# A change to a kernel

A Trainium2 kernel in raw Bass. Each change is traced through the code before it is run; then its result is given, and at the end why.

## The inputs

From the reference program:

~~~python
kernel_name = 'mk_seq_postln_d1_jaxref_r8_45a0e1'
~~~

The reference program's inputs, by name, type and shape:

~~~text
L0_attn_x: float32 [2, 1024, 128]
L0_attn_w_qkv: float32 [128, 384]
L0_attn_q_scale: float32 [8]
L0_attn_k_scale: float32 [8]
L0_attn_w_proj: float32 [128, 128]
L0_attn_b_proj: float32 [128]
L0_ffn_w1_w: float32 [512, 128]
L0_ffn_w1_s: float32 [512]
L0_ffn_w2_w: float32 [512, 128]
L0_ffn_w2_s: float32 [512]
L0_ffn_h1_w: float32 [512, 512]
L0_ffn_h1_s: float32 [512]
L0_ffn_h2_w: float32 [512, 512]
L0_ffn_h2_s: float32 [512]
L0_ffn_w3_w: float32 [128, 512]
L0_ffn_w3_s: float32 [128]
~~~

## The kernel

This version passes the check below. Parts that the changes do not touch are left out, as marked.

~~~python
from contextlib import ExitStack
import numpy as np
import concourse.bass as bass
from concourse import mybir
F32 = mybir.dt.float32
F32R = mybir.dt.float32r
BF16 = mybir.dt.bfloat16
I32 = mybir.dt.int32
ALU = mybir.AluOpType
ACT = mybir.ActivationFunctionType
AX = mybir.AxisListType
P = 128
BATCH, SEQ, DIM = 2, 1024, 128
HEADS, HD = 16, 8
TOK = BATCH * SEQ
HID = 512
CH = 512
NCH = TOK // CH
TILES = CH // P
HG = 4
NG = HEADS // HG
KT = SEQ // P
STEPS = NG * KT
BLOCKS = CH // 32
PARTS = 2
QROWS = PARTS * PARTS * HD
MPARTS = 3
HM = HID // P
# ... lines 29 to 35 stand in the diff
C_Q, C_QS, C_K, C_KS = 17, 18, 19, 20
C_QLOW, C_KLOW = 21, 22
NCOL = 23
C_S2H = NCOL
# ... lines 40 to 51 left out
GELU_TILES = (((0,), (1,), (2,), (3,)), ((0, 1), (2, 3)))
ACTS = HM + len(GELU_TILES[0]) + len(GELU_TILES[1])
HELD_STEPS = (2, 14, 18, 19, 20, 22, 25, 29)
SPLIT_SLOTS = ((42, 42, 42, 43), (52, 52, 54, 55))
# ... lines 56 to 78 stand in the diff
            return ctx.enter_context(nc.sbuf_tensor(name, shape, dt))
        def sem(name):
            return ctx.enter_context(nc.semaphore(name))
# ... lines 82 to 84 left out
        xT = sb("xT", [P, TOK], F32)
        xb = sb("xb", [P, NCH * TILES, P], F32)
        wq = sb("wq", [P, 5 * P], F32)
# ... lines 88 to 93 stand in the diff
        ident = sb("ident", [P, P], F32)
        bias_b = sb("bias_b", [P, P], F32)
        wp = sb("wp", [P, P], F32)
        srow = sb("srow", [1, 2 * HD], F32)
# ... lines 98 to 101 left out
        mhalf = sb("mhalf", [P, TILES], F32)
        warm = sb("warm", [P, CH], BF16)
        ones_k = sb("ones_k", [P, P], BF16)
        ka = sb("ka", [P, 2, SEQ], F32R)
# ... lines 106 to 108 left out
        v_all = sb("v_all", [P, BATCH, NG, KT, HG, VW], F32)
# ... lines 110 to 129 left out
        x_lo = sb("x_lo", [P, CH], F32R)
        g_hi = sb("g_hi", [P, HM, CH], F32R)
        g_lo = sb("g_lo", [P, HM, CH], F32R)
        h1_raw, h2_raw = ffn[:, 0:STAGE], sb("h2_raw", [P, STAGE], F32)
        w_raw = ffn[:, 0:H1 + HM * P]
        prep = probs[:].rearrange("p a h q -> p (a h q)")
        sq_k, rinv_k, rot_k, sq_q, rinv_q, rot_q, sq_k1 = (prep[:, i * CH:(i + 1) * CH] for i in range(7))
        held = [ffn[:, STAGE + i * CH:STAGE + (i + 1) * CH] for i in range(8)]
        h_k, h_q, h_k1, rinv_k1, rot_k1 = held[0:5]
        late_sets = (held[5:8], held[2:5])
        MT = HG * TILES
        spread = r1[:].rearrange("p t c -> p (t c)")
        neg_max, max_res, max_parts = spread[:, 0:MT], spread[:, MT:2 * MT], spread[:, 2 * MT:5 * MT]
        max_padded = spread[:, 2 * MT:2 * MT + P]
        max_row = spread[0:MPARTS * MT, 2 * P:2 * P + P // 2].bitcast(BF16)
# ... lines 145 to 154 stand in the diff
        in_res = sem("in_res")
        in_h1 = sem("in_h1")
        in_h2 = sem("in_h2")
        in_w123 = sem("in_w123")
        consts = sem("consts")
        v_ones = sem("v_ones")
# ... lines 161 to 164 left out
        qk_proj = sem("qk_proj")
        v_proj = sem("v_proj")
        sq_done = sem("sq_done")
        late_sq = sem("late_square_done")
        var_ready = sem("var_ready")
        ln_done = sem("ln_done")
        rinv_done = sem("rinv_done")
        rot_done = sem("rot_done")
        direct = sem("direct_rows_written")
        parts_done = sem("parts_done")
        v_evac = sem("v_evac")
# ... lines 176 to 181 left out
        exp_done = sem("exp_done")
        pv_done = sem("pv_done")
        o_copied = sem("o_copied")
        mix_ready = sem("mix_ready")
        mix_free = sem("mix_free")
# ... lines 187 to 227 left out
        HT = TILES // 2
        HC = CH // 2
        def parts_of(t, at):
            return parts[:, t % 2].rearrange("p a (i q) -> p i a q", i=2)[:, at]
# ... lines 232 to 248 stand in the diff
            sp.dma_start(bias_b[:], bias).then_inc(in_res, 16)
            sp.dma_start(wp[:], w_proj).then_inc(in_res, 16)
            sp.dma_start(xb[:], x_n.rearrange("(t p) c -> p t c", p=P)).then_inc(in_res, 16)
            def stored_rows(k_tiles, q_tiles):
                for t in k_tiles:
                    sp.wait_ge(k_out[t], STORED)
                for t in q_tiles:
                    sp.wait_ge(q_out[t], STORED)
            def load_rows(dst, scr, g, t0, count, signal):
                sp.dma_start(dst.bitcast(F32), strips(scr, g)[:, :, bass.ds(t0, count)]).then_inc(signal, 16)
            def load_group(c, g, shifted=False, values=True, free=True):
                slot = g % 2
                if free:
                    sp.wait_ge(pv_done, (4 * c + g - 1) * KT)
# ... lines 263 to 265 left out
                if shifted:
                    for j in range(HG):
                        sp.dma_start(qm[32 * j:32 * j + MPARTS, slot], m_scr[:, HG * g + j, bass.ds(c * CH, CH)]).then_inc(shift_in[slot], 16)
                if values:
                    vw = KT * HG * VW
                    sp.dma_start(va[:, slot].rearrange("p k h v -> p (k h v)"),
                                 v_all[:].rearrange("p b g k h v -> p (b g k h v)")[:, bass.ds(b * NG * vw + g * vw, vw)]).then_inc(aug_in[slot], 16)
            def maxima(n, c, g):
                sp.wait_ge(max_split, n + 1)
                load_rows(ka[:, 0], k_scr, g, c // 2 * SEQ, SEQ, max_in)
                load_rows(qa[:, 0], q_scr, g, c * CH, CH, max_in)
                sp.wait_ge(max_rows, n + 1)
                for i in range(MPARTS):
                    sp.dma_start(m_scr[i, bass.ds(HG * g, HG), bass.ds(c * CH, CH)],
                                 max_row[i * MT:(i + 1) * MT, :]).then_inc(max_stored, 16)
            sp.wait_ge(bound_flag, 1)
            wide = sp.value_load(flags_i[0:1, 0:1], min_val=0, max_val=1)
            with sp.If(wide == 1):
                stored_rows((0, 1), (0,))
                sp.wait_ge(direct, 7)
# ... lines 286 to 294 stand in the diff
                sp.wait_ge(qk_ready, 2 * STEPS)
                with sp.Fori(1, NCH) as c:
                    with sp.Fori(0, NG) as g:
                        maxima(NG * c + g, c, g)
                sp.wait_ge(max_stored, 16 * MPARTS * NG * NCH)
                sp.wait_ge(v_evac, 4)
                with sp.Fori(1, NCH) as c:
                    for g in range(NG):
                        load_group(c, g, shifted=True)
            with sp.If(wide == 0):
                sp.wait_ge(v_evac, 2)
# ... lines 306 to 313 left out
                sp.wait_ge(v_evac, 4)
# ... lines 315 to 317 left out
            for hf in range(2):
                sp.wait_ge(last_y, hf + 1)
                t0 = (NCH - 1) * TILES + hf * HT
                sp.dma_start(out.rearrange("(t p) c -> p t c", p=P)[:, t0:t0 + HT, :], yo[:, hf * HT:(hf + 1) * HT, :]).then_inc(last_stored, 16)
            sp.wait_ge(last_stored, 32)
        @block.gpsimd
        def _(pool):
            pool.memset(v_all[:], 1.0).then_inc(v_ones, 1)
# ... lines 326 to 328 left out
            def stage(dst, src, blocks, signal):
                pool.dma_start(dst.rearrange("p (k o) -> p k o", k=blocks), src.rearrange("(k p) o -> p k o", p=P)).then_inc(signal, 16)
            def store(n, t, at):
                rows = (k_scr, q_scr)[at][:, t * CH:(t + 1) * CH].rearrange("(r b a) t -> r b a t", b=PARTS, a=PARTS)
                for i in range(PARTS):
                    pool.wait_ge(parts_done, PARTS * n + i + 1)
                    pool.dma_start((rows[:, i, :, :], rows[:, :, i, :])[at],
                                 parts_of(t, at)[:, i:i + 1, :].bitcast(F32).to_broadcast([P, PARTS, CH])).then_inc((k_out, q_out)[at][t], 16)
            pool.wait_ge(qk_proj, 4)
# ... lines 338 to 354 left out
            def finish(c):
# ... lines 356 to 358 left out
                pool.dma_start(out.rearrange("(t p) c -> p t c", p=P)[:, bass.ds(c * TILES, TILES), :], yo).then_inc(stored, 16)
                pool.wait_ge(stored, 16 * (c + 1))
                pool.nop().then_inc(yo_free, 1)
            pool.nop().then_inc(yo_free, 1)
            with pool.Fori(0, NCH - 1) as c:
                finish(c)
            for n in range(4):
                tiles = slice((n % 2) * HT, (n % 2 + 1) * HT)
                pool.wait_ge(last_var, n + 1)
                pool.tensor_tensor(rs[:, tiles], ve[:, tiles], mhalf[:, tiles], ALU.pow).then_inc(last_rstd, 1)
# ... lines 369 to 378 stand in the diff
                return pe.matmul(bank, mean8[:], squares, start=True, stop=True)
            def logits(c, step, pair, shifted):
                g, kt = divmod(step, KT)
                slot = g % 2
                if isinstance(c, int) and g < 2 and not shifted:
                    if pair == 0 and step in DIRECT:
                        pe.wait_ge(direct, DIRECT[step])
                elif kt == 0 and pair == 0:
                    if isinstance(c, int):
                        loads = ROWS_ONLY + LOADED * (g // 2) if shifted else LOADED
                    else:
                        loads = (ROWS_ONLY if shifted else 0) + LOADED * (2 * c + g // 2)
                    pe.wait_ge(aug_in[slot], loads)
# ... lines 392 to 398 stand in the diff
                    if shifted:
                        m_rows = slice(rows.start, rows.start + MPARTS)
                        mm = pe.matmul(s_tile(u)[:, i, :], ones_k[m_rows, :], qm[m_rows, slot, :], start=False, stop=True)
                mm.then_inc(qk_ready, 1)
            def values(c, step):
                g, kt = divmod(step, KT)
                pe.wait_ge(exp_done, 64 * c + 2 * step + 2)
                if kt == 0:
                    wait(pe, o_copied, 4 * c + g)
                for h in range(HG):
                    v = v_all[:, 0, g, kt, h, :] if isinstance(c, int) and c == 0 and g < 2 else va[:, g % 2, kt, h, :]
                    mm = pe.matmul(ps[32 * h:32 * h + VW, O_BANK, :], v, probs[:, step % 4, h, :],
                                   start=(kt == 0), stop=(kt == KT - 1))
                mm.then_inc(pv_done, 1)
            use = [0]
            def mix(base):
                n = use[0]
                use[0] += 1
                wait(pe, mix_free, base + n)
                return ps[:, MIX_BANK, :]
            def project(base, c):
                bank = mix(base)
                pe.wait_ge(attn_turned, c + 1)
                for i in range(TILES):
                    mm = pe.matmul(bank[:, i * P:(i + 1) * P], attnT[:, i * P:(i + 1) * P], wp[:], start=True, stop=True)
                mm.then_inc(mix_ready, 1)
            def x_transpose(base, c):
                bank = mix(base)
                pe.wait_ge(x1_ready, c + 1)
                for i in range(TILES):
                    mm = pe.transpose(bank[:, i * P:(i + 1) * P], x1[:, i, :], ident[:])
                mm.then_inc(mix_ready, 1)
            def w_at(col0):
                return w_hi[:, col0:col0 + P], w_lo[:, col0:col0 + P]
            def up(base, c, i, passes):
                m, w = i // 2, (W1, W2)[i % 2]
                bank = mix(base)
                pe.wait_ge(xs_ready, c + 1)
                todo = [(a, x) for a in w_at(w + m * P)[:1 + (passes > 2)] for x in (x_hi[:], x_lo[:])]
                for j, (a, x) in enumerate(todo):
                    mm = pe.matmul(bank, a, x, start=(j == 0), stop=(j == len(todo) - 1))
                mm.then_inc(mix_ready, 1)
            def from_tiles(bank, c, layer, w_of, first, passes):
                for k in range(HM):
# ... lines 443 to 445 left out
                    for i, (w, x) in enumerate(todo):
                        mm = pe.matmul(bank, w, x, start=(k == 0 and i == 0), stop=(k == HM - 1 and i == len(todo) - 1))
                mm.then_inc(mix_ready, 1)
# ... lines 449 to 452 left out
            def y_transpose(base, c):
                bank = mix(base)
                pe.wait_ge(yT_ready, c + 1)
                for i in range(TILES):
                    mm = pe.transpose(bank[:, i * P:(i + 1) * P], yT[:, i * P:(i + 1) * P], ident[:])
                mm.then_inc(mix_ready, 1)
            def ffn_at(base, c, slot, passes):
# ... lines 460 to 463 left out
                if slot in UP_SLOTS:
                    up(base, c, UP_SLOTS.index(slot), passes)
                for layer in range(2):
                    if slot in HIDDEN_SLOTS[layer]:
                        hidden(base, c, layer, HIDDEN_SLOTS[layer].index(slot), passes)
                if slot == DOWN_SLOT:
                    down(base, c, passes)
                if slot == Y_SLOT:
                    y_transpose(base, c)
            def first_task(n):
# ... lines 474 to 480 stand in the diff
                elif kind == "v":
                    mm = project_v(bank, i)
                elif kind == "var":
                    pe.wait_ge(late_sq, i + 1)
                    mm = variance(bank, late_sets[i % 2][0])
                else:
                    t, of = LATE[i]
                    pe.wait_ge(in_x[t], 16)
                    mm = proj(of + (QS if kind == "swap" else 0), bank, t)
                mm.then_inc(mix_ready, 1)
# ... lines 491 to 502 stand in the diff
                        first_task(TASK_SLOTS.index(2 * step + 1))
                assert use[0] == len(TASKS) == MIX_FIRST
            def keep_warm(count):
                for _ in range(count):
                    pe.matmul(ps[:, MIX_BANK, :], warm[:, 0:P], warm[:], start=True, stop=True)
            def chunk(c, passes, shifted):
                base = MIX_CHUNK * (c - 1) + MIX_FIRST
                use[0], given = 0, 0
                for step in range(STEPS):
                    logits(c, step, 0, shifted)
                    if passes and step in WARM_STEPS:
                        pe.wait_ge(mix_free, base + use[0])
# ... lines 515 to 524 left out
            def last_layer(done, bank0, layer, w_of, tiles, passes):
                for k in range(HM):
                    order = [(m, part) for m in range(tiles) for part in range(2)]
                    if k < HM - 1:
                        order.sort(key=lambda at: at[1])
                    for n, (m, part) in enumerate(order):
# ... lines 531 to 539 left out
                        for i, a in enumerate(w_at(w_of(k, m))[:1 + (passes > 2)]):
                            mm = pe.matmul(ps[:, bank0 + m, :], a, (g_hi, g_lo)[part][:, k, :], start=(k == 0 and part == 0 and i == 0),
                                           stop=(k == HM - 1 and part == 1 and i == (passes > 2)))
                        if k == HM - 1 and part == 1:
                            mm.then_inc(done, 1)
            def last_chunk(passes):
                c = NCH - 1
                def turned(step, bank0, src, after=(0, 0)):
                    for hf in range(2):
                        pe.wait_ge(last_given, step + hf + 1)
                        for i in range(HT):
                            mm = pe.transpose(ps[:, bank0 + hf, i * P:(i + 1) * P], src(hf * HT + i), ident[:])
                        mm.then_inc(last_ready, 1)
                        keep_warm(after[hf])
                pe.wait_ge(mix_free, MIX_CHUNK * (NCH - 1) + MIX_FIRST)
# ... lines 555 to 557 left out
                for hf in range(2):
                    pe.wait_ge(last_given, G_ATTN + hf + 1)
                    for i in range(HT):
                        mm = pe.matmul(ps[:, 4 + hf, i * P:(i + 1) * P], attnT[:, (hf * HT + i) * P:(hf * HT + i + 1) * P], wp[:],
                                       start=True, stop=True)
                    mm.then_inc(last_ready, 1)
# ... lines 564 to 566 left out
                for m in range(HM):
                    for i, w in enumerate((W1, W2)):
                        terms = [(a, x) for a in w_at(w + m * P)[:1 + (passes > 2)] for x in (x_hi[:], x_lo[:])]
                        for j, (a, x) in enumerate(terms):
                            mm = pe.matmul(ps[:, 2 * m + i, :], a, x, start=(j == 0), stop=(j == len(terms) - 1))
                        mm.then_inc(last_up, 1)
# ... lines 573 to 576 left out
            def later_chunks(passes, shifted):
                with pe.Fori(1, NCH) as c:
                    chunk(c, passes, shifted)
                    assert use[0] == MIX_CHUNK
                last_chunk(passes)
# ... lines 582 to 612 stand in the diff
                for u in range(MT):
                    h, t = divmod(u, TILES)
                    if u >= 3:
                        pe.wait_ge(max_taken, MT * n + u - 2)
                    rows = slice(32 * h, 32 * h + QROWS)
                    for i in range(2):
                        mm = pe.matmul(s_tile(u)[:, i, :], qa[rows, 0, t * P:(t + 1) * P],
                                       ka[rows, 0, i * CH:(i + 1) * CH], start=True, stop=True)
                    mm.then_inc(max_logits, 1)
                pe.wait_ge(max_split, n + 2)
                pe.transpose(ps[:, MIX_BANK, 0:P], max_padded, ident[:]).then_inc(max_turned, 1)
            with pe.If(wide == 0):
# ... lines 625 to 629 left out
                    later_chunks(2, False)
                with pe.Else():
                    later_chunks(4, False)
# ... lines 633 to 639 stand in the diff
                pe.wait_ge(ones_set, 1)
                first_chunk(True)
                pe.wait_ge(lo_flag, 1)
                pe.wait_ge(exp_done, 2 * STEPS)
                pe.wait_ge(mix_free, MIX_FIRST)
                with pe.Fori(NG, NG * NCH) as n:
                    row_maxima(n)
                pe.wait_ge(max_rows, NG * NCH)
# ... lines 648 to 686 stand in the diff
                    act.wait_ge(parts_done, PARTS * (n + 2))
                nc.scalar.activation(late_sets[n % 2][0], ps[:, MIX_BANK, :], ACT.Square).then_inc(late_sq, 1)
            def late_inverse_root(n):
                at = TASKS.index(("var", n))
                dst = late_sets[n % 2][0]
                act.wait_ge(mix_ready, at + 1)
                nc.scalar.activation(dst, ps[:, MIX_BANK, :], ACT.Ln, bias=eps_c[:]).then_inc(mix_free, 1)
                act.wait_ge(mix_free, at + 1)
                nc.scalar.activation(dst, dst, ACT.Exp, scale=-0.5).then_inc(rinv_done, 1)
            def exp(c, u):
                step, pair = divmod(u, 2)
                act.wait_ge(qk_ready, 64 * c + u + 1)
                if pair == 0:
                    wait(act, pv_done, 32 * c + step - 3)
                nc.scalar.activation(probs[:, step % 4, 2 * pair:2 * pair + 2, :], s_tile(u), ACT.Exp).then_inc(exp_done, 1)
# ... lines 702 to 704 left out
            def gelu(c, layer):
                for i, tiles in enumerate(GELU_TILES[layer]):
                    act.wait_ge(pre_ready, ACTS * c + gelu_count(layer, i))
                    cols = slice(tiles[0] * CH, (tiles[-1] + 1) * CH)
# ... lines 709 to 714 stand in the diff
                    late_inverse_root(RINV_PAIRS.index(u))
            act.preload_act_table_set("exp_and_others")
            with act.Fori(1, NCH) as c:
                for step in range(STEPS):
                    for pair in range(2):
                        exp(c, 2 * step + pair)
                    if step in GATE_STEPS:
                        gate(c - 1, GATE_STEPS.index(step))
                    if step in GELU_STEPS:
                        gelu(c - 1, GELU_STEPS.index(step))
            act.preload_act_table(ACT.Silu)
            for hf in range(2):
                act.wait_ge(last_ready, R_X + hf + 1)
                nc.scalar.copy(x_hi[:, hf * HC:(hf + 1) * HC], ps[:, hf, 0:HC]).then_inc(last_x_high, 1)
            for m in range(HM):
                act.wait_ge(last_up, 2 * m + 1)
                nc.scalar.activation(act_o[:, m * CH:(m + 1) * CH], ps[:, 2 * m, :], ACT.Silu, scale=col[:, C_S1 + m:C_S1 + m + 1]).then_inc(last_act, 1)
            act.preload_act_table(ACT.Gelu)
            for layer in range(2):
                for m in range(HM):
                    act.wait_ge(last_hidden, HM * layer + m + 1)
                    act.wait_ge(last_split, HM * layer + m + 1)
                    nc.scalar.activation(act_o[:, m * CH:(m + 1) * CH], ps[:, HM * layer + m, :], ACT.Gelu,
                                         scale=col[:, (C_H1, C_H2)[layer] + m:(C_H1, C_H2)[layer] + m + 1]).then_inc(last_act, 1)
            act.wait_ge(last_act, 3 * HM)
            for m in range(HM // 2, HM):
                nc.scalar.copy(g_hi[:, m, :], act_o[:, m * CH:(m + 1) * CH]).then_inc(last_high_act, 1)
        @block.vector
        def _(dve):
            links = [0]
            def link(ins, base):
                links[0] += 1
                ins.then_inc(chain, 1)
# ... lines 748 to 751 left out
            dve.wait_ge(in_cols, 16)
            link(nc.vector.tensor_scalar(col[:, C_Q:C_QS + 1], col[:, C_Q:C_QS + 1], HD ** -0.5, None, ALU.mult), 0)
            nc.vector.tensor_scalar(col[:, C_S2H:C_S2H + HM], col[:, C_S2:C_S2 + HM], 0.5, None, ALU.mult)
            dve.wait_ge(in_scales, 16)
            for i in range(2):
                ins = nc.vector.tensor_reduce(flags[:, i:i + 1], srow[:, i * HD:(i + 1) * HD], AX.X, ALU.max, apply_absolute_value=True)
            link(ins, 0)
# ... lines 759 to 770 stand in the diff
                dve.wait_ge(rinv_done, n)
                link(nc.vector.tensor_tensor(h, h, rinv, ALU.mult), 0)
            written = [0]
            def direct_rows(h, lo, n, g, low, dst):
                src = spread[:, 0:n]
                wait(dve, direct, written[0])
                written[0] += 1
                link(nc.vector.stream_shuffle(src, h[:, lo:lo + n], [HD * g + m // 4 for m in range(32)]), 0)
                link(nc.vector.tensor_copy(x_hi[:, 0:n], src), 0)
                nc.vector.scalar_tensor_tensor(out=dst, in0=x_hi[:, 0:n].bitcast(F32), scalar=col[:, low:low + 1], in1=src,
                                               op0=ALU.mult, op1=ALU.add).then_inc(direct, 1)
            def rows_parts(n, t, at, h):
                if t >= 2:
                    dve.wait_ge((k_out, q_out)[at][t - 2], STORED)
                dst = parts_of(t, at)
# ... lines 786 to 818 stand in the diff
                n = use[0]
                use[0] += 1
                dve.wait_ge(mix_ready, base + n + 1)
                return n
            mix_bank = ps[:, MIX_BANK, :]
            def turn_o(c, g):
                dve.wait_ge(pv_done, KT * (4 * c + g + 1))
# ... lines 826 to 838 left out
            def layer_norm(cb, src):
                for i in range(TILES):
                    ins = nc.vector.bn_stats(stats[:, i, :], src[:, i, :])
                link(ins, cb)
                nc.vector.memset(ve[:], 0.0)
                for i in range(TILES):
                    ins = nc.vector.bn_aggr(mv[:, i, :], stats[:, i, :])
                link(ins, cb)
                nc.vector.tensor_scalar(ve[:], mv[:, :, 1], EPS_LN, None, ALU.add).then_inc(var1, 1)
            def scale_rows_of(n, src, dst):
                dve.wait_ge(rstd, n)
                for i in range(TILES):
                    ins = nc.vector.tensor_scalar(dst[:, i, :], src[:, i, :], mv[:, i, 0:1], rs[:, i:i + 1],
# ... lines 852 to 868 left out
            def pre_activation(base, m, c0, signal, gated=False):
                n = mixed(base)
                a, b = (v[:, m * CH:(m + 1) * CH] for v in (pre_a, pre_b))
                if gated:
                    ins = nc.vector.scalar_tensor_tensor(out=b, in0=mix_bank, scalar=col[:, c0 + m:c0 + m + 1], in1=a,
                                                         op0=ALU.mult, op1=ALU.mult)
                else:
                    ins = nc.vector.tensor_scalar(a, mix_bank, col[:, c0 + m:c0 + m + 1], None, ALU.mult)
# ... lines 877 to 927 left out
            def late_products(n):
                h = late_sets[n % 2][1]
                mixed(0)
                t, of = LATE[n]
                dve.wait_ge(late_sq, n + 1)
                turned_by(mix_bank, of, t, h).then_inc(mix_free, 1)
            def late_swap(n):
                t, of = LATE[n]
                k = mixed(0)
                use[0] += 1
                turned_by(mix_bank, of + QS, t, late_sets[n % 2][2]).then_inc(mix_free, 1)
                dve.wait_ge(mix_free, k + 1)
            def late_sum(n):
                h, rot = late_sets[n % 2][1:]
                link(nc.vector.tensor_tensor(h, h, rot, ALU.add), 0)
# ... lines 943 to 949 stand in the diff
                k = mixed(0)
                for i in range(TILES):
                    ins = nc.vector.tensor_copy(v_all[:, t // 2, :, (t % 2) * TILES + i, :, 0:HD],
                                                mix_bank[:, i * P:(i + 1) * P].rearrange("p (g h d) -> p g h d", g=NG, h=HG))
                ins.then_inc(mix_free, 1)
                dve.wait_ge(mix_free, k + 1)
                dve.nop().then_inc(v_evac, 1)
            w_max = stats[:].rearrange("p t s -> p (t s)")
            def split_weights(raw, at, n):
                hi = w_hi[:, at:at + n]
                link(nc.vector.tensor_copy(hi, raw), 0)
                return nc.vector.tensor_tensor(w_lo[:, at:at + n], raw, hi.bitcast(F32), ALU.subtract)
            def largest_low(i, at, n):
                return nc.vector.tensor_reduce(w_max[:, i:i + 1], w_lo[:, at:at + n].bitcast(F32), AX.X, ALU.max, apply_absolute_value=True)
            def turn_group(g):
                turn_o(0, g)
# ... lines 966 to 971 stand in the diff
                turn_group(0)
                late_swap(0)
                dve.wait_ge(in_h1, 16)
# ... lines 975 to 1031 left out
            def row_maxima(n):
                for u in range(MT):
                    dve.wait_ge(max_logits, MT * n + u + 1)
                    ins = nc.vector.tensor_reduce(neg_max[:, u:u + 1], s_tile(u).rearrange("p a q -> p (a q)"), AX.X, ALU.max, negate=True)
# ... lines 1036 to 1066 left out
            def last_norm(hf, a, b):
                tiles = range(hf * HT, (hf + 1) * HT)
                link(nc.vector.tensor_tensor(half_of(r1[:].rearrange("p t c -> p (t c)"), hf), a, b, ALU.add), cb)
                for i in tiles:
                    ins = nc.vector.bn_stats(stats[:, i, :], r1[:, i, :])
                link(ins, cb)
                for i in tiles:
                    ins = nc.vector.bn_aggr(mv[:, i, :], stats[:, i, :])
                link(ins, cb)
                nc.vector.tensor_scalar(ve[:, tiles[0]:tiles[-1] + 1], mv[:, tiles[0]:tiles[-1] + 1, 1], EPS_LN, None, ALU.add).then_inc(last_var, 1)
            def last_scaled(n, hf, dst):
                dve.wait_ge(last_rstd, n + 1)
                for i in range(hf * HT, (hf + 1) * HT):
                    ins = nc.vector.tensor_scalar(dst[:, i, :], r1[:, i, :], mv[:, i, 0:1], rs[:, i:i + 1], ALU.subtract, ALU.mult)
# ... lines 1081 to 1102 left out
            for hf in range(2):
                dve.wait_ge(last_x_high, hf + 1)
                nc.vector.tensor_tensor(half_of(x_lo, hf), ps[:, hf, 0:HC], half_of(x_hi, hf).bitcast(F32), ALU.subtract).then_inc(last_given, 1)
            for m in range(HM):
# ... lines 1107 to 1109 left out
                nc.vector.scalar_tensor_tensor(out=a, in0=ps[:, 2 * m + 1, :], scalar=col[:, C_S2 + m:C_S2 + m + 1],
                                               in1=a, op0=ALU.mult, op1=ALU.mult).then_inc(last_read, 1)
# ... lines 1112 to 1118 left out
            for hf in range(2):
                nc.vector.tensor_scalar(half_of(yT, hf), half_of(ps[:, 0, :], hf), col[:, C_W3:C_W3 + 1], None, ALU.mult).then_inc(last_given, 1)
            for hf in range(2):
                dve.wait_ge(last_ready, R_Y + hf + 1)
                last_norm(hf, ps[:, 1 + hf, 0:HC], half_of(x1.rearrange("p t c -> p (t c)"), hf))
            dve.wait_ge(yo_free, c + 1)
            for hf in range(2):
                last_scaled(2 + hf, hf, yo).then_inc(last_y, 1)
def kernel(**inputs):
# ... lines 1128 to 1131 left out
    swap = (np.arange(DIM) // HD) * HD + (np.arange(DIM) + HD // 2) % HD
    w = a["attn_w_qkv"]
    w_q, w_k, w_v = w[:, :DIM], w[:, DIM:2 * DIM], w[:, 2 * DIM:]
# ... lines 1135 to 1137 left out
    half = HD // 2
    freqs = (np.float32(1.0) / np.float32(1250) ** (np.arange(half, dtype=np.float32) / np.float32(half))).astype(np.float32)
    angle = np.outer(np.arange(SEQ, dtype=np.float32), freqs).astype(np.float32)[:, d_of % half].T
    sign = np.where(d_of < half, -1.0, 1.0).astype(np.float32)[:, None]
    rows_of = np.arange(DIM).reshape(NG, HG, HD).transpose(1, 0, 2).reshape(-1)
    strip_row = np.arange(P)[:, None] % 32
    q_low, k_low = (-(strip_row // n % 2).astype(np.float32) for n in (1, 2))
# ... lines 1145 to 1158 stand in the diff
    sent, args = {}, []
    for name, v in arrays.items():
        v = np.ascontiguousarray(v)
        sent[f"in_{name}"] = v
        args.append(nc.dram_tensor(f"in_{name}", v.shape, mybir.dt.from_np(v.dtype), kind="ExternalInput").ap())
    out = nc.dram_tensor("out_y", (TOK, DIM), F32, kind="ExternalOutput").ap()
    build(nc, *args, out)
    r = run_bass_kernel_spmd(nc, [sent], core_ids=[0])
    return r.results[0]["out_y"].reshape(BATCH, SEQ, DIM)
~~~

## The check

Each version is built for the chip and then run in the instruction-level simulator with its race detector on. The run must end, and the outputs must be finite and agree with the reference within bounds. A version can fail by a data race, a semaphore race, a deadlock, NaN or inf, wrong values, a read of memory that it has not written, or a refusal by the build. The simulator fills memory that was never written with NaN and refuses most reads of bytes that still belong to an earlier tile.

## Change 1, to the kernel above

~~~diff
--- before.py
+++ after.py
@@ -29,7 +29,7 @@
 VW = HD + 1
 EPS_RMS, EPS_LN = 1e-6, 1e-5
 LOGIT_BOUND = 60.0
-MIX_FIRST = 18
+MIX_FIRST = 19
 MIX_CHUNK = 20
 CHAIN_CHUNK = 29
 C_S1, C_S2, C_H1, C_H2, C_W3 = 0, 4, 8, 12, 16
@@ -56,23 +56,36 @@
 X_SLOT, DOWN_SLOT, Y_SLOT = 12, 56, 59
 PROJ_SLOT = 5
 Q, K, QS, KS, V = range(5)
+W_AT = {K: 0, KS: P, Q: 2 * P, QS: 3 * P, V: 4 * P}
 DIRECT = {0: 2, 2: 3, 4: 4, 8: 6, 12: 7}
 LATE = ((1, Q), (2, K), (2, Q), (3, K), (3, Q))
-TASKS = (("proj", 0), ("swap", 0), ("var", 0),
+TASKS = (("v", 1), ("proj", 0), ("swap", 0), ("var", 0),
          ("proj", 1), ("swap", 1), ("var", 1),
          ("proj", 2), ("swap", 2), ("var", 2), ("v", 2),
          ("proj", 3), ("swap", 3), ("var", 3),
          ("proj", 4), ("swap", 4), ("var", 4), ("v", 3), ("flag", 0))
-TASK_SLOTS = (10, 18, 22, 23, 26, 30, 31, 34, 38, 40, 42, 46, 48, 50, 54, 56, 59, 62)
+TASK_SLOTS = (5, 10, 18, 22, 23, 26, 30, 31, 34, 38, 40, 42, 46, 48, 50, 54, 56, 59, 62)
+V_PAIR = 7
 SQUARE_PAIRS = (11, 23, 31, 43, 51)
 RINV_PAIRS = (22, 30, 38, 49, 57)
+def tiles_in_turn(swaps):
+    order, found = [0, 1, 2], []
+    for u in range(2 * STEPS):
+        if u in swaps:
+            order[0], order[1] = order[1], order[0]
+        found.append(order.pop(0))
+        order.append(found[-1])
+    assert found[-3:] == [0, 1, 2]
+    return found
+TILE_SWAPS = (43, 54)
+TILE_OF = tiles_in_turn(TILE_SWAPS)
 def gelu_count(layer, i):
     return HM + sum(len(GELU_TILES[n]) for n in range(layer)) + i + 1
 def wait(eng, sem, count):
     if isinstance(count, int) and count <= 0:
         return
     eng.wait_ge(sem, count)
-def build(nc, x_t, x_n, w_qkv, cols, scale_rows, bias, w_proj, w1, w2, h1, h2, w3, cosines, sines, means, eye, out):
+def build(nc, x_t, x_n, w_qkv, cols, scale_rows, bias, w_proj, w1, w2, h1, h2, w3, tables, means, eye, out):
     ctx = ExitStack()
     with ctx:
         def sb(name, shape, dt):
@@ -88,6 +101,7 @@
         col = sb("col", [P, NCOL + HM], F32)
         rope = sb("rope", [P, 4 * CH], F32)
         cosT, sinT = rope[:, 0:SEQ], rope[:, SEQ:2 * SEQ]
+        rope_t = rope[:].rearrange("p (a t) -> p a t", a=2)
         attnT, yT = rope[:, 0:CH], rope[:, CH:2 * CH]
         x1, yo = (rope[:, i * CH:(i + 1) * CH].rearrange("p (t c) -> p t c", t=TILES) for i in (2, 3))
         mean8 = sb("mean8", [P, P], F32)
@@ -145,10 +159,12 @@
         part16 = spread[:, 3 * P:3 * P + MT // 2].bitcast(BF16)
         ps = ctx.enter_context(nc.psum_tensor("ps", [P, 8, CH], F32))
         O_BANK, MIX_BANK = 6, 7
-        in_w = sem("in_w")
+        in_wk = sem("in_wk")
+        in_wq = sem("in_wq")
         in_wv = sem("in_wv")
+        in_x_first = sem("in_x_first_half")
         in_x = [sem(f"in_x{t}") for t in range(NCH)]
-        in_rope = [sem("in_rope0"), sem("in_rope1")]
+        in_rope = [sem("in_rope0"), sem("in_rope1"), sem("in_rope2")]
         in_cols = sem("in_cols")
         in_means = sem("in_means")
         in_scales = sem("in_scales")
@@ -232,17 +248,20 @@
         def strips(scr, g):
             return scr.rearrange("(j r) t -> j r t", j=HG)[:, bass.ds(HD * PARTS * PARTS * g, HD * PARTS * PARTS)]
         def s_tile(u):
-            return ps[:, 2 * (u % 3):2 * (u % 3) + 2, :]
+            return ps[:, 2 * TILE_OF[u]:2 * TILE_OF[u] + 2, :]
         @block.sync
         def _(sp):
             def load_x(t):
                 sp.dma_start(xT[:, t * CH:(t + 1) * CH], x_t[:, t * CH:(t + 1) * CH]).then_inc(in_x[t], 16)
-            sp.dma_start(wq[:, 0:4 * P], w_qkv[:, 0:4 * P]).then_inc(in_w, 16)
-            sp.dma_start(col[:, 0:NCOL], cols).then_inc(in_cols, 16)
-            sp.dma_start(sinT[:, 0:CH], sines[:, 0:CH]).then_inc(in_rope[0], 16)
+            def load_tables(n, t0, t1):
+                sp.dma_start(rope_t[:, :, t0:t1], tables.rearrange("p (a t) -> p a t", a=2)[:, :, t0:t1]).then_inc(in_rope[n], 16)
+            sp.dma_start(wq[:, 0:2 * P], w_qkv[:, 0:2 * P]).then_inc(in_wk, 16)
+            load_tables(0, 0, HC)
+            sp.dma_start(wq[:, 2 * P:4 * P], w_qkv[:, 2 * P:4 * P]).then_inc(in_wq, 16)
+            load_tables(1, HC, CH)
             load_x(1)
             sp.dma_start(wq[:, 4 * P:5 * P], w_qkv[:, 4 * P:5 * P]).then_inc(in_wv, 16)
-            sp.dma_start(sinT[:, CH:SEQ], sines[:, CH:SEQ]).then_inc(in_rope[1], 16)
+            load_tables(2, CH, SEQ)
             for t in range(2, NCH):
                 load_x(t)
             sp.dma_start(ident[:], eye).then_inc(in_res, 16)
@@ -286,9 +305,9 @@
                 with sp.Fori(0, NG) as g:
                     maxima(g, 0, g)
                 sp.wait_ge(max_stored, 16 * MPARTS * NG)
-                sp.wait_ge(v_evac, 2)
                 for g in range(2):
                     load_group(0, g, shifted=True, values=False, free=False)
+                sp.wait_ge(v_evac, 2)
                 load_group(0, 2, shifted=True)
                 load_group(0, 3, shifted=True)
                 stored_rows((2, 3), (1, 2, 3))
@@ -369,10 +388,12 @@
         @block.tensor
         def _(pe):
             def proj(i, bank, t):
-                return pe.matmul(bank, wq[:, i * P:(i + 1) * P], xT[:, t * CH:(t + 1) * CH], start=True, stop=True)
+                return pe.matmul(bank, wq[:, W_AT[i]:W_AT[i] + P], xT[:, t * CH:(t + 1) * CH], start=True, stop=True)
+            def proj_half(i, bank, hf):
+                return pe.matmul(bank, wq[:, W_AT[i]:W_AT[i] + P], xT[:, hf * HC:(hf + 1) * HC], start=True, stop=True)
             def project_v(bank, t):
                 for i in range(TILES):
-                    mm = pe.matmul(bank[:, i * P:(i + 1) * P], xT[:, t * CH + i * P:t * CH + (i + 1) * P], wq[:, V * P:(V + 1) * P],
+                    mm = pe.matmul(bank[:, i * P:(i + 1) * P], xT[:, t * CH + i * P:t * CH + (i + 1) * P], wq[:, W_AT[V]:W_AT[V] + P],
                                    start=True, stop=True)
                 return mm
             def variance(bank, squares):
@@ -392,7 +413,9 @@
                     if shifted:
                         pe.wait_ge(shift_in[slot], SHIFTED * (2 * c + g // 2 + 1))
                 u = 2 * step + pair
-                wait(pe, exp_done, 64 * c + (u - 2 if u >= 3 else (0, -2, -1)[u]) if u >= 3 or not isinstance(c, int) else 0)
+                before = max(v for v in range(-2 * STEPS, u) if TILE_OF[v % (2 * STEPS)] == TILE_OF[u])
+                if before >= 0 or not isinstance(c, int):
+                    pe.wait_ge(exp_done, 64 * c + before + 1)
                 for i in range(2):
                     rows = slice(32 * (2 * pair + i), 32 * (2 * pair + i) + QROWS)
                     mm = pe.matmul(s_tile(u)[:, i, :], ka[rows, slot, kt * P:(kt + 1) * P], qa[rows, slot, :], start=True, stop=not shifted)
@@ -474,7 +497,7 @@
                 kind, i = TASKS[n]
                 bank = mix(0)
                 if n == 0:
-                    pe.wait_ge(rot_done, 6)
+                    pe.wait_ge(rot_done, 8)
                 if kind == "flag":
                     pe.wait_ge(w_split, 1)
                     mm = pe.matmul(bank[0:1, 0:1], ve[:, 0:1], ones_c[:], start=True, stop=True)
@@ -491,12 +514,17 @@
             def first_chunk(shifted):
                 use[0], given = 0, 0
                 for step in range(STEPS):
+                    if step == 1:
+                        pe.wait_ge(rot_done, 7)
+                        pe.wait_ge(ln_done, 4)
                     logits(0, step, 0, shifted)
                     logits(0, step, 1, shifted)
                     if 2 * step in TASK_SLOTS:
                         first_task(TASK_SLOTS.index(2 * step))
                     if step == 1:
                         pe.wait_ge(o_rows_set, 1)
+                    if step == KT // 2 + 1:
+                        pe.wait_ge(v_evac, 2)
                     if step:
                         values(0, step - 1)
                     if 2 * step + 1 in TASK_SLOTS:
@@ -582,31 +610,37 @@
             pe.wait_ge(warm_set, 1)
             for _ in range(WARM):
                 pe.matmul(ps[:, MIX_BANK, :], warm[:, 0:P], warm[:], start=True, stop=True)
-            pe.wait_ge(in_w, 16)
-            pe.wait_ge(in_x[0], 16)
-            proj(K, ps[:, 0, :], 0).then_inc(qk_proj, 1)
-            proj(KS, ps[:, 1, :], 0).then_inc(qk_proj, 1)
+            pe.wait_ge(in_wk, 16)
+            pe.wait_ge(in_x_first, 16)
+            proj_half(K, ps[:, 0, 0:HC], 0).then_inc(qk_proj, 1)
+            proj_half(KS, ps[:, 1, 0:HC], 0).then_inc(qk_proj, 1)
             pe.wait_ge(in_means, 16)
             pe.wait_ge(sq_done, 1)
-            variance(ps[:, 4, :], sq_k).then_inc(var_ready, 1)
+            variance(ps[:, 0, HC:CH], sq_k[:, 0:HC]).then_inc(var_ready, 1)
+            pe.wait_ge(in_wq, 16)
+            pe.wait_ge(in_x[0], 16)
             proj(Q, ps[:, 2, :], 0).then_inc(qk_proj, 1)
             proj(QS, ps[:, 3, :], 0).then_inc(qk_proj, 1)
             pe.wait_ge(sq_done, 2)
             variance(ps[:, 5, :], sq_q).then_inc(var_ready, 1)
             pe.wait_ge(in_x[1], 16)
             proj(K, ps[:, MIX_BANK, :], 1).then_inc(qk_proj, 1)
+            proj_half(K, ps[:, 4, 0:HC], 1).then_inc(qk_proj, 1)
+            proj_half(KS, ps[:, 4, HC:CH], 1).then_inc(qk_proj, 1)
             proj(KS, ps[:, O_BANK, :], 1).then_inc(qk_proj, 1)
             pe.wait_ge(in_wv, 16)
+            pe.wait_ge(rot_done, 2)
+            project_v(ps[:, 1, :], 0).then_inc(v_proj, 1)
+            pe.wait_ge(ln_done, 1)
+            pe.wait_ge(sq_done, 3)
+            variance(ps[:, 0, :], sq_k1).then_inc(var_ready, 1)
             pe.wait_ge(ln_done, 2)
-            project_v(ps[:, 5, :], 0).then_inc(v_proj, 1)
-            pe.wait_ge(sq_done, 3)
-            variance(ps[:, 4, :], sq_k1).then_inc(var_ready, 1)
-            pe.wait_ge(rot_done, 2)
-            project_v(ps[:, 0, :], 1).then_inc(v_proj, 1)
+            pe.wait_ge(sq_done, 4)
+            variance(ps[:, 5, 0:HC], sq_k[:, HC:CH]).then_inc(var_ready, 1)
             pe.wait_ge(bound_flag, 1)
             wide = pe.value_load(flags_i[0:1, 0:1], min_val=0, max_val=1)
             pe.wait_ge(rot_done, 4)
-            pe.wait_ge(v_evac, 2)
+            pe.wait_ge(v_evac, 1)
             pe.wait_ge(ln_done, 3)
             def row_maxima(n):
                 pe.wait_ge(max_in, 16 * 2 * (n + 1))
@@ -633,7 +667,8 @@
                 pe.nop()
             with pe.Else():
                 pe.wait_ge(in_res, 64)
-                pe.wait_ge(rot_done, 6)
+                pe.wait_ge(rot_done, 8)
+                pe.wait_ge(ln_done, 4)
                 with pe.Fori(0, NG) as n:
                     row_maxima(n)
                 pe.wait_ge(max_rows, NG)
@@ -648,39 +683,49 @@
                 later_chunks(4, True)
         @block.scalar
         def _(act):
-            act.dma_start(xT[:, 0:CH], x_t[:, 0:CH]).then_inc(in_x[0], 16)
-            act.dma_start(cosT[:, 0:CH], cosines[:, 0:CH]).then_inc(in_rope[0], 16)
+            act.dma_start(xT[:, 0:HC], x_t[:, 0:HC]).then_inc(in_x_first, 16)
+            act.dma_start(col[:, 0:NCOL], cols).then_inc(in_cols, 16)
             act.dma_start(mean8[:], means).then_inc(in_means, 16)
+            act.dma_start(xT[:, HC:CH], x_t[:, HC:CH]).then_inc(in_x[0], 16)
             act.dma_start(srow[:], scale_rows).then_inc(in_scales, 16)
-            act.dma_start(cosT[:, CH:SEQ], cosines[:, CH:SEQ]).then_inc(in_rope[1], 16)
             act.preload_act_table_set("natural_log_exp_and_others")
             act.wait_ge(consts, 1)
             def square(bank, dst):
                 nc.scalar.activation(dst, bank, ACT.Square).then_inc(sq_done, 1)
-            def inverse_root(n, bank, dst):
+            def logarithm(n, bank, dst):
                 act.wait_ge(var_ready, n)
                 nc.scalar.activation(dst, bank, ACT.Ln, bias=eps_c[:]).then_inc(ln_done, 1)
-                act.wait_ge(ln_done, n)
+            def inverse_root(ln, dst):
+                act.wait_ge(ln_done, ln)
                 nc.scalar.activation(dst, dst, ACT.Exp, scale=-0.5).then_inc(rinv_done, 1)
-            def take_v(n, bank):
-                act.wait_ge(v_proj, n)
-                if n == 1:
-                    act.wait_ge(v_ones, 1)
+            def copy_v(t, bank):
                 for i in range(TILES):
-                    ins = nc.scalar.copy(v_all[:, 0, :, (n - 1) * TILES + i, :, 0:HD],
+                    ins = nc.scalar.copy(v_all[:, 0, :, t * TILES + i, :, 0:HD],
                                          bank[:, i * P:(i + 1) * P].rearrange("p (g h d) -> p g h d", g=NG, h=HG))
                 ins.then_inc(v_evac, 1)
             act.wait_ge(qk_proj, 1)
-            square(ps[:, 0, :], sq_k)
-            inverse_root(1, ps[:, 4, :], rinv_k)
+            square(ps[:, 0, 0:HC], sq_k[:, 0:HC])
+            logarithm(1, ps[:, 0, HC:CH], rinv_k[:, 0:HC])
+            inverse_root(1, rinv_k[:, 0:HC])
             act.wait_ge(qk_proj, 3)
             square(ps[:, 2, :], sq_q)
-            inverse_root(2, ps[:, 5, :], rinv_q)
+            logarithm(2, ps[:, 5, :], rinv_q)
+            inverse_root(2, rinv_q)
             act.wait_ge(qk_proj, 5)
             square(ps[:, MIX_BANK, :], sq_k1)
-            take_v(1, ps[:, 5, :])
-            inverse_root(3, ps[:, 4, :], rinv_k1)
-            take_v(2, ps[:, 0, :])
+            act.wait_ge(qk_proj, 6)
+            square(ps[:, 4, 0:HC], sq_k[:, HC:CH])
+            act.wait_ge(v_ones, 1)
+            act.wait_ge(v_proj, 1)
+            copy_v(0, ps[:, 1, :])
+            logarithm(3, ps[:, 0, :], rinv_k1)
+            logarithm(4, ps[:, 5, 0:HC], rinv_k[:, HC:CH])
+            inverse_root(4, rinv_k[:, HC:CH])
+            def late_v(n):
+                act.wait_ge(mix_ready, n + 1)
+                copy_v(1, ps[:, MIX_BANK, :])
+                act.wait_ge(v_evac, 2)
+                act.nop().then_inc(mix_free, 1)
             def late_square(n):
                 act.wait_ge(mix_ready, TASKS.index(("proj", n)) + 1)
                 if n >= 2:
@@ -709,6 +754,10 @@
                     nc.scalar.activation(act_o[:, cols], pre_a[:, cols], ACT.Gelu).then_inc(act_done, 1)
             for u in range(2 * STEPS):
                 exp(0, u)
+                if u == 0:
+                    inverse_root(3, rinv_k1)
+                if u == V_PAIR:
+                    late_v(TASKS.index(("v", 1)))
                 if u in SQUARE_PAIRS:
                     late_square(SQUARE_PAIRS.index(u))
                 if u in RINV_PAIRS:
@@ -759,12 +808,16 @@
             link(nc.vector.tensor_scalar(flags[:, 2:3], flags[:, 0:1], flags[:, 1:2], HD ** 0.5, ALU.mult, ALU.mult), 0)
             link(nc.vector.tensor_scalar(flags[:, 3:4], flags[:, 2:3], LOGIT_BOUND, None, ALU.is_gt), 0)
             nc.vector.tensor_copy(flags_i[:, 0:1], flags[:, 3:4]).then_inc(bound_flag, 1)
-            dve.wait_ge(in_rope[0], 32)
+            dve.wait_ge(in_rope[0], 16)
             def turned_by(bank, of, t, dst):
                 table, at = ((cosT, (C_Q, C_K)), (sinT, (C_QS, C_KS)))[of >= QS]
                 half = (t % 2) * CH
                 return nc.vector.scalar_tensor_tensor(out=dst, in0=bank, scalar=col[:, at[of % 2]:at[of % 2] + 1],
                                                       in1=table[:, half:half + CH], op0=ALU.mult, op1=ALU.mult)
+            def turned_half(bank, of, hf, dst):
+                table, at = ((cosT, (C_Q, C_K)), (sinT, (C_QS, C_KS)))[of >= QS]
+                return nc.vector.scalar_tensor_tensor(out=dst, in0=bank, scalar=col[:, at[of % 2]:at[of % 2] + 1],
+                                                      in1=table[:, hf * HC:(hf + 1) * HC], op0=ALU.mult, op1=ALU.mult)
             def rope_of(count, h, rot, rinv, n):
                 dve.wait_ge(rot_done, count)
                 link(nc.vector.tensor_tensor(h, h, rot, ALU.add), 0)
@@ -786,33 +839,38 @@
                 nc.vector.tensor_copy(dst[:, 0, :], h).then_inc(parts_done, 1)
                 dve.wait_ge(parts_done, PARTS * n + 1)
                 nc.vector.tensor_tensor(dst[:, 1, :], h, dst[:, 0, :].bitcast(F32), ALU.subtract).then_inc(parts_done, 1)
+            first, second = slice(0, HC), slice(HC, CH)
             dve.wait_ge(qk_proj, 2)
-            turned_by(ps[:, 1, :], KS, 0, rot_k).then_inc(rot_done, 1)
+            turned_half(ps[:, 1, first], KS, 0, rot_k[:, first]).then_inc(rot_done, 1)
             dve.wait_ge(sq_done, 1)
-            turned_by(ps[:, 0, :], K, 0, h_k).then_inc(rot_done, 1)
-            rope_of(2, h_k, rot_k, rinv_k, 1)
-            direct_rows(h_k, 0, CH // 2, 0, C_KLOW, ka[:, 0, 0:CH // 2])
+            turned_half(ps[:, 0, first], K, 0, h_k[:, first]).then_inc(rot_done, 1)
+            rope_of(2, h_k[:, first], rot_k[:, first], rinv_k[:, first], 1)
+            direct_rows(h_k, 0, HC, 0, C_KLOW, ka[:, 0, first])
+            dve.wait_ge(in_rope[1], 16)
             dve.wait_ge(qk_proj, 4)
             turned_by(ps[:, 3, :], QS, 0, rot_q).then_inc(rot_done, 1)
             dve.wait_ge(sq_done, 2)
             turned_by(ps[:, 2, :], Q, 0, h_q).then_inc(rot_done, 1)
             rope_of(4, h_q, rot_q, rinv_q, 2)
             direct_rows(h_q, 0, CH, 0, C_QLOW, qa[:, 0])
-            direct_rows(h_k, CH // 2, CH // 2, 0, C_KLOW, ka[:, 0, CH // 2:CH])
-            dve.wait_ge(qk_proj, 6)
-            dve.wait_ge(in_rope[1], 32)
+            dve.wait_ge(qk_proj, 8)
+            dve.wait_ge(in_rope[2], 16)
             turned_by(ps[:, O_BANK, :], KS, 1, rot_k1).then_inc(rot_done, 1)
             dve.wait_ge(rot_done, 5)
             nc.vector.memset(ps[:, O_BANK, :], 0.0).then_inc(o_rows_set, 1)
-            dve.wait_ge(sq_done, 3)
+            turned_half(ps[:, 4, second], KS, 1, rot_k[:, second]).then_inc(rot_done, 1)
+            dve.wait_ge(sq_done, 4)
+            turned_half(ps[:, 4, first], K, 1, h_k[:, second]).then_inc(rot_done, 1)
+            rope_of(7, h_k[:, second], rot_k[:, second], rinv_k[:, second], 3)
+            direct_rows(h_k, HC, HC, 0, C_KLOW, ka[:, 0, second])
             turned_by(ps[:, MIX_BANK, :], K, 1, h_k1).then_inc(rot_done, 1)
-            rope_of(6, h_k1, rot_k1, rinv_k1, 3)
+            rope_of(8, h_k1, rot_k1, rinv_k1, 4)
             direct_rows(h_k1, 0, CH, 0, C_KLOW, ka[:, 0, CH:SEQ])
-            rows_parts(0, 0, 0, h_k)
-            rows_parts(1, 0, 1, h_q)
             direct_rows(h_k, 0, CH, 1, C_KLOW, ka[:, 1, 0:CH])
             direct_rows(h_q, 0, CH, 1, C_QLOW, qa[:, 1])
             direct_rows(h_k1, 0, CH, 1, C_KLOW, ka[:, 1, CH:SEQ])
+            rows_parts(0, 0, 0, h_k)
+            rows_parts(1, 0, 1, h_q)
             rows_parts(2, 1, 0, h_k1)
             use = [0]
             def mixed(base):
@@ -943,7 +1001,7 @@
             def late_rows(n):
                 a, h = late_sets[n % 2][:2]
                 t, of = LATE[n]
-                dve.wait_ge(rinv_done, 4 + n)
+                dve.wait_ge(rinv_done, 5 + n)
                 link(nc.vector.tensor_tensor(h, h, a, ALU.mult), 0)
                 rows_parts(3 + n, t, 1 - of, h)
             def late_v(t):
@@ -966,6 +1024,7 @@
                 link(normalise(0, g), 0)
             def first_chunk():
                 half = HM * HID // 2
+                use[0] = 1
                 def split_half(raw, at, i):
                     return split_weights(raw[:, i * half:(i + 1) * half], at + i * half, half)
                 late_products(0)
@@ -1145,14 +1204,14 @@
     same_head = np.arange(P)[:, None] // HD == np.arange(P)[None, :] // HD
     arrays = {
         "x_t": x.T, "x_n": x,
-        "w_qkv": np.concatenate([w_q[:, rows_of], w_k[:, rows_of], w_q[:, rows_of[swap]], w_k[:, rows_of[swap]], w_v], axis=1),
+        "w_qkv": np.concatenate([w_k[:, rows_of], w_k[:, rows_of[swap]], w_q[:, rows_of], w_q[:, rows_of[swap]], w_v], axis=1),
         "cols": np.concatenate([by_tile(a["ffn_w1_s"]), by_tile(a["ffn_w2_s"]), by_tile(a["ffn_h1_s"]), by_tile(a["ffn_h2_s"]),
                                 a["ffn_w3_s"][:, None], q_s[:, None], q_s[swap][:, None], k_s[:, None], k_s[swap][:, None], q_low, k_low], axis=1),
         "scale_rows": np.concatenate([a["attn_q_scale"], a["attn_k_scale"]])[None, :],
         "bias": np.broadcast_to(a["attn_b_proj"][None, :], (P, DIM)),
         "w_proj": a["attn_w_proj"][rows_of],
         "w1": a["ffn_w1_w"].T, "w2": a["ffn_w2_w"].T, "h1": a["ffn_h1_w"].T, "h2": a["ffn_h2_w"].T, "w3": a["ffn_w3_w"].T,
-        "cosines": np.cos(angle).astype(np.float32), "sines": (np.sin(angle) * sign).astype(np.float32),
+        "tables": np.concatenate([np.cos(angle).astype(np.float32), (np.sin(angle) * sign).astype(np.float32)], axis=1),
         "means": (same_head / HD).astype(np.float32), "eye": np.eye(P, dtype=np.float32),
     }
     nc = bacc.Bacc("TRN2", target_bir_lowering=False, num_devices=1)
~~~

### Trace

1. Hunks in order.
 - Constants: `MIX_FIRST` 18→19, `W_AT`, a new first task `("v", 1)` at slot 5, `V_PAIR`, `TILE_SWAPS`/`TILE_OF`.
 - Buffers and semaphores: `rope_t`; `in_w` split into `in_wk`/`in_wq`; `in_x_first`; three `in_rope`.
 - `s_tile` uses `TILE_OF`; sync loads are reordered and a `v_evac` wait moves.
 - PE helpers `proj_half` and `W_AT`; the logits wait is computed; the first task waits `rot_done` 8; `first_chunk` gains waits at steps 1 and 5.
 - PE prologue: K of tile 0 is done in halves, in banks 0, 1 and 4; variances go to banks 0 and 5; V to bank 1.
 - ACT: loads, `logarithm`/`inverse_root` split, `copy_v`, `late_v`, and `inverse_root(3)` after `exp(0, 0)`.
 - DVE: `turned_half`, reordered rope and row work, `rinv_done` 5+n, `use[0] = 1`.
 - Host: weights reordered, `tables` joined.

2. Weights. The host order is k, k-swap, q, q-swap, v; `W_AT` gives K 0, KS P, Q 2P, QS 3P, V 4P. `in_wk` covers 0:2P and `in_wq` 2P:4P. Each is waited for before use. The tables hold cosines in columns 0:1024 and sines in 1024:2048, matching `cosT`/`sinT`. Closed.

3. x loads. The K halves wait `in_x_first`, columns 0:HC. Q needs 0:CH; PE has waited `in_x_first` earlier and then `in_x[0]`. `proj_half(K, ..., 1)` reads columns HC:CH, also loaded. DVE waits `in_rope[0]`, then `[1]` before q, and `[2]` before columns CH:SEQ. Closed.

4. Tile rotation. With swaps at 43 and 54, u=0,1,2 give tiles 0,1,2, and the assertion fixes the last three at 0,1,2. For u=0,1,2 in chunk 0, `before` is -3,-2,-1, so there is no wait. For u=3, `before` is 0 and the wait is `exp_done` 1. In a later chunk u=0 waits 64c-2. This protects each tile from its previous reader. Closed.

5. Prologue banks against first logits. u=0 writes banks 0,1: bank 0 was last read by `logarithm(3)` (`ln_done` 3) and bank 1 by `copy_v` (`v_evac` 1). u=1 writes banks 2,3: `rot_done` 4. u=2 writes banks 4,5: `rot_done` 7 and `ln_done` 4 at step 1. All are waited for. Closed.

6. Counts. `rot_done` runs 1,2 (k first half), 3,4 (q), 5 (swap, tile 1), 6,7 (k second half), 8 (k1). `rinv_done` runs k first, q, k second, k1; the DVE arguments 1,2,3,4 fit that order, and the late ones start at 5. `direct` runs k first 1, q 2, k second 3, k1 4, group one 5,6,7, matching `DIRECT`. The task list has 19 entries and 19 slots; DVE starts at `use[0] = 1` because ACT frees the V task. Closed.

7. Bank sharing in the prologue. Could PE write bank 0 while DVE reads it? PE issues `variance(ps[:, 0, HC:CH], sq_k[:, 0:HC])` after `sq_done` 1; DVE issues `turned_half(ps[:, 0, first], K, ...)` after `sq_done` 1 too. Nothing else stands between them: PE waits only `in_means` besides. The columns are disjoint, but the Trainium skill's PSUM page says that two engines on one bank × quadrant at once collide even at disjoint columns. Bank 4 is alike: ACT squares `ps[:, 4, 0:HC]` at `qk_proj` 6 while PE may still write `ps[:, 4, HC:CH]` for `qk_proj` 7. This stays open as a bank conflict.

8. Scratch life. `prep` is `probs` flattened, with `sq_k, rinv_k, rot_k, sq_q, rinv_q, rot_q, sq_k1` as 512-column slices 0..6. `probs[:, step % 4, 2 * pair:2 * pair + 2, :]` for u=0 is columns 0:1024, that is `sq_k` and `rinv_k`; for u=1 it is 1024:2048, that is `rot_k` and `sq_q`. Is every scratch value consumed before the first exponentials?
 - Old order: k's rope used `rinv_k` and `rot_k` whole before `direct` 1, and `DIRECT[0]` = 2 put `logits(0, 0, 0)` after it.
 - New order: the second half is `rope_of(7, h_k[:, second], rot_k[:, second], rinv_k[:, second], 3)`, issued on DVE after q's `direct_rows`, hence after the instruction that raises `direct` to 2.
 - `exp(0, 0)` waits `qk_ready` 1 only; its `pv_done` count is -3 and is skipped by `wait`. PE raises `qk_ready` 1 after `rot_done` 4, `v_evac` 1, `ln_done` 3 and `direct` 2.
 - None of these follows the second-half rope. `rot_done` 7 and `ln_done` 4 are waited for only at `step == 1`, after both step-0 logits, and `rot_done` 7 precedes the rope's add and multiply anyway.

9. Follow it. ACT order: `inverse_root(4, rinv_k[:, HC:CH])` writes columns 768:1024 and raises `rinv_done` to 3; `exp(0, 0)` then writes columns 0:1024. DVE, after `rinv_done` 3, reads columns 768:1024 in `tensor_tensor(h, h, rinv, ALU.mult)`. That read signals only `chain`, which ACT does not wait on here. So ACT's overwrite and DVE's read of `rinv_k[:, second]` are unordered. `exp(0, 1)` at columns 1024:2048 likewise meets DVE's write of `rot_k[:, second]` (columns 1280:1536), raising `rot_done` 6, and its read by the add. With `direct` at 2, DVE still has a full-bank turn, a memset and two half turns before the rope, so the overlap is likely in time too. The lines of `exp` and `inverse_root` are printed; lines 625-629 at the start of the narrow branch are not, and no printed line orders the pair.

10. `rinv_k1` and `h_k1` lie in `held`, on `ffn`, so the late `inverse_root(3)` does not touch `probs`; `sq_k1` is consumed before `ln_done` 3. Closed.

11. The wide branch. DVE's k1 rows wait `rinv_done` 4, which ACT raises after `exp(0, 0)`; with shifted logits that exponential waits on maxima, whose rows are stored only after k1's parts. That is a cycle, but only when `wide` is 1, which needs scale maxima with a product above about 21. Ordinary scales do not reach it.

12. Ranking. The unordered overwrite of `rinv_k` and `rot_k` halves by the first exponentials is present on the narrow path in every schedule, with the bank 0 sharing beside it; the wide cycle needs unusual inputs. The forecast is a data race reported in the first chunk or the prologue.

Verdict before the run: it fails with a data race (chance of passing: 6 in 100).

### Result

The version failed with a data race.

~~~text
PsumBankConflict: PSUM bank conflict (core 0): DVE READ(ps) and the earlier PE WRITE(ps) both use PSUM bank 0, partitions 0-31, and nothing orders them: the earlier instruction is PE instruction #11 and engine DVE is only synchronized with PE instructions through #10.
Prior Instruction I-595 :  PE Matmult wait:S[sq_done]>=1 out=[dt.float32@ps_set+256:[[4096, 128], [1, 256]]] in=[dt.float32@probs_set:[[8192, 128], [1, 256]], dt.float32@mean8_set:[[128, 128], [1, 128]]] start_tensor_calc=True stop_tensor_calc=True tile_size=(128, 128) tile_position=(0, 0)  update:S[var_ready]++1
Current Instruction I-5729 : DVE TensorScalarPtr wait:S[sq_done]>=1 out=[dt.float32@ffn_set+2048:[[6144, 128], [1, 256]]] in=[dt.float32@ps_set:[[4096, 128], [1, 256]], dt.float32@col_set+19:[[27, 128], [1, 1]], dt.float32@rope_set:[[2048, 128], [1, 256]]] op0=AluOpType.mult reverse0=False op1=AluOpType.mult reverse1=False apply_transpose=False is_tensor_scalar_addr=False is_scalar_tensor_tensor=True is_tensor_tensor_scan=False negate_second_output=False  update:S[rot_done]++1
~~~

## Trying a fix

Step 7 found it: I-595 writes bank 0 and I-5729 reads it, both behind `sq_done` 1. The variance needs its own bank; bank 4 is idle. Bank 4's three readers and writers need order too, step 9's halves need other `probs` slices, and step 11's cycle an earlier root.

~~~diff
--- before.py
+++ after.py
@@ -149,4 +149,5 @@
         prep = probs[:].rearrange("p a h q -> p (a h q)")
         sq_k, rinv_k, rot_k, sq_q, rinv_q, rot_q, sq_k1 = (prep[:, i * CH:(i + 1) * CH] for i in range(7))
+        rinv_k_end, rot_k_end = (prep[:, i * CH:(i + 1) * CH] for i in (8, 9))
         held = [ffn[:, STAGE + i * CH:STAGE + (i + 1) * CH] for i in range(8)]
         h_k, h_q, h_k1, rinv_k1, rot_k1 = held[0:5]
@@ -617,5 +618,5 @@
             pe.wait_ge(in_means, 16)
             pe.wait_ge(sq_done, 1)
-            variance(ps[:, 0, HC:CH], sq_k[:, 0:HC]).then_inc(var_ready, 1)
+            variance(ps[:, 4, 0:HC], sq_k[:, 0:HC]).then_inc(var_ready, 1)
             pe.wait_ge(in_wq, 16)
             pe.wait_ge(in_x[0], 16)
@@ -706,5 +707,5 @@
             act.wait_ge(qk_proj, 1)
             square(ps[:, 0, 0:HC], sq_k[:, 0:HC])
-            logarithm(1, ps[:, 0, HC:CH], rinv_k[:, 0:HC])
+            logarithm(1, ps[:, 4, 0:HC], rinv_k[:, 0:HC])
             inverse_root(1, rinv_k[:, 0:HC])
             act.wait_ge(qk_proj, 3)
@@ -714,5 +715,5 @@
             act.wait_ge(qk_proj, 5)
             square(ps[:, MIX_BANK, :], sq_k1)
-            act.wait_ge(qk_proj, 6)
+            act.wait_ge(qk_proj, 7)
             square(ps[:, 4, 0:HC], sq_k[:, HC:CH])
             act.wait_ge(v_ones, 1)
@@ -720,6 +721,7 @@
             copy_v(0, ps[:, 1, :])
             logarithm(3, ps[:, 0, :], rinv_k1)
-            logarithm(4, ps[:, 5, 0:HC], rinv_k[:, HC:CH])
-            inverse_root(4, rinv_k[:, HC:CH])
+            logarithm(4, ps[:, 5, 0:HC], rinv_k_end[:, HC:CH])
+            inverse_root(4, rinv_k_end[:, HC:CH])
+            inverse_root(3, rinv_k1)
             def late_v(n):
                 act.wait_ge(mix_ready, n + 1)
@@ -755,6 +757,4 @@
             for u in range(2 * STEPS):
                 exp(0, u)
-                if u == 0:
-                    inverse_root(3, rinv_k1)
                 if u == V_PAIR:
                     late_v(TASKS.index(("v", 1)))
@@ -859,8 +859,8 @@
             dve.wait_ge(rot_done, 5)
             nc.vector.memset(ps[:, O_BANK, :], 0.0).then_inc(o_rows_set, 1)
-            turned_half(ps[:, 4, second], KS, 1, rot_k[:, second]).then_inc(rot_done, 1)
             dve.wait_ge(sq_done, 4)
+            turned_half(ps[:, 4, second], KS, 1, rot_k_end[:, second]).then_inc(rot_done, 1)
             turned_half(ps[:, 4, first], K, 1, h_k[:, second]).then_inc(rot_done, 1)
-            rope_of(7, h_k[:, second], rot_k[:, second], rinv_k[:, second], 3)
+            rope_of(7, h_k[:, second], rot_k_end[:, second], rinv_k_end[:, second], 3)
             direct_rows(h_k, HC, HC, 0, C_KLOW, ka[:, 0, second])
             turned_by(ps[:, MIX_BANK, :], K, 1, h_k1).then_inc(rot_done, 1)
~~~

Bank 4 is rewritten only after `sq_done` 2, which follows the first logarithm; its square now follows both projections and precedes both DVE reads. Slices 8 and 9 are first overwritten by `exp(0, 4)`, whose logits wait `direct` 3, after the second-half rope. All counts keep their order. The remaining risks are a left-out alias of `probs` and a fault later in the first chunk, such as the new V task, that the early stop hid. Chance of passing: 77 in 100.

The patched version passed the check.

The run confirms that the reported conflict is gone and that no other fault shows; the patched version was not run on a chip. The bank 4 waits, slices 8 and 9, and the moved `inverse_root(3, rinv_k1)` were not tested alone. The patch cures the fault. It gives up the change's placing of that root behind the first exponential. It also orders ACT's square of `ps[:, 4, 0:HC]` before DVE's KS turn of `ps[:, 4, second]`, two reads of one bank × quadrant by different engines that nothing printed ordered.

## Why change 1 failed

The rule that decides the case is on the PSUM page of the Trainium skill: a TensorE write and a VectorE access collide on one bank × quadrant even at disjoint columns. Before the change the first variance wrote `ps[:, 4, :]`, a bank of its own, so one shared count could release both engines safely.

A chip would be harmed when the two overlap: the same page reports `PSUM_COLLISION` and wrong data in the reader. This kernel on a chip is not run.

The trace in hindsight. Step 7 names the deciding pair, semaphore and rule, yet leaves them "open as a bank conflict", while step 12 ranks the scratch overwrite first; the message reports bank 0. That overwrite (steps 8 and 9) rests partly on left-out narrow-branch lines; the runs do not settle it, though the patched version moves the second halves to later slices of `probs`. The bank 4 sharing in step 7 is real too by the printed lines: the square waited for `qk_proj` 6 only, and the KS projection that raises `qk_proj` to 7 writes the same bank. No step names the third party on that bank, DVE's KS turn, which `qk_proj` 8 released without any wait for ACT's square. The run stopped before it could report either pair. Step 11's wide cycle goes as well by the printed lines, since `inverse_root(3, rinv_k1)` now precedes the first exponential; no result shown tests that cycle.

To carry over. When two half-width results are packed into one PSUM bank, check that every two accesses to that bank in the same 32-partition quadrant by different engines (TensorE writes, VectorE and ScalarE reads and writes) are ordered, since disjoint columns do not separate them. Two engines released by the same semaphore value are not ordered with each other by that value.
